# A change to a kernel

A Trainium2 kernel in raw Bass. Each change is traced through the code before it is run; then its result is given, and at the end why.

## The inputs

From the reference program:

~~~python
kernel_name = 'mk_seq_postln_d1_jaxref_r8_341154'
_drawn_inputs = setup_inputs
def setup_inputs(seed: int=0):
    np.random.seed(seed)
    _w = jnp.asarray
    def _L0_attn_setup():
        import jax, jax.numpy as jnp
        import numpy as np
        EMBED_DIM = 128
        NUM_HEADS = 16
        HEAD_DIM = EMBED_DIM // NUM_HEADS
        key = jax.random.key(seed)
        k1, k2, k3 = jax.random.split(key, 3)
        inputs = jax.random.normal(k1, (4, 256, EMBED_DIM), dtype=jnp.float32)
        rotation_params = jax.random.normal(k2, (NUM_HEADS, HEAD_DIM), dtype=jnp.float32)
        entangle_params = jax.random.normal(k3, (NUM_HEADS, HEAD_DIM), dtype=jnp.float32)
        return {'inputs': inputs, 'rotation_params': rotation_params, 'entangle_params': entangle_params}
    _L0_attn_in = _L0_attn_setup()
    def _L0_ffn_setup():
        import jax, jax.numpy as jnp
        import numpy as np
        DIM = 128
        def _reference_tuple_inner(x, W_r, W_k, W_v, mu_r, mu_k):
            B, T, C = x.shape
            x_prev = jnp.concatenate([jnp.zeros((B, 1, C), x.dtype), x[:, :-1, :]], axis=1)
            xr = mu_r * x + (1.0 - mu_r) * x_prev
            xk = mu_k * x + (1.0 - mu_k) * x_prev
            r = jax.nn.sigmoid(jnp.einsum('btc,dc->btd', xr, W_r))
            k = jnp.einsum('btc,dc->btd', xk, W_k)
            k_act = jnp.square(jax.nn.relu(k))
            out = r * jnp.einsum('btc,dc->btd', k_act, W_v)
            new_state = x[:, -1, :]
            return (out, new_state)
        key = jax.random.key(seed)
        ks = jax.random.split(key, 6)
        B, T, C = (8, 256, DIM)
        x = jax.random.normal(ks[0], (B, T, C), dtype=jnp.float32)
        s = 1.0 / np.sqrt(C)
        W_r = jax.random.uniform(ks[1], (C, C), jnp.float32, -s, s)
        W_k = jax.random.uniform(ks[2], (C, C), jnp.float32, -s, s)
        W_v = jax.random.uniform(ks[3], (C, C), jnp.float32, -s, s)
        mu_r = jax.random.uniform(ks[4], (C,), jnp.float32)
        mu_k = jax.random.uniform(ks[5], (C,), jnp.float32)
        return {'x': x, 'W_r': W_r, 'W_k': W_k, 'W_v': W_v, 'mu_r': mu_r, 'mu_k': mu_k}
    _L0_ffn_in = _L0_ffn_setup()
    _d = {'L0_attn_inputs': _L0_attn_in['inputs'], 'L0_attn_rotation_params': _L0_attn_in['rotation_params'], 'L0_attn_entangle_params': _L0_attn_in['entangle_params'], 'L0_ffn_W_r': _L0_ffn_in['W_r'], 'L0_ffn_W_k': _L0_ffn_in['W_k'], 'L0_ffn_W_v': _L0_ffn_in['W_v'], 'L0_ffn_mu_r': _L0_ffn_in['mu_r'], 'L0_ffn_mu_k': _L0_ffn_in['mu_k']}
    _x0 = _d['L0_attn_inputs']
    _d['L0_attn_inputs'] = jax.random.normal(jax.random.fold_in(jax.random.key(seed), 1), (2, 1024, 128), dtype=_x0.dtype)
    del _x0
    return _d
def setup_inputs(seed=0):
    import zlib
    import numpy as np
    out = dict(_drawn_inputs(seed))
    spreads = {}
    factors = {'L0_ffn_W_r': 3.117, 'L0_ffn_mu_r': 6.206}
    for name, (base, spread) in spreads.items():
        noise = np.random.default_rng([zlib.crc32(name.encode()), seed]).standard_normal(out[name].shape)
        drawn = base * np.exp(spread * noise) if base else spread * noise
        out[name] = jnp.asarray(drawn.astype(out[name].dtype))
    for name, factor in factors.items():
        out[name] = (out[name] * factor).astype(out[name].dtype)
    return out
~~~

## The kernel

This version passes the check below. Parts that the changes do not touch are left out, as marked.

~~~python
from contextlib import ExitStack
import concourse.bass as bass
from concourse import mybir
ALU = mybir.AluOpType
ACT = mybir.ActivationFunctionType
F32 = mybir.dt.float32
BF16 = mybir.dt.bfloat16
AX = mybir.AxisListType
def build_attention_ffn(
    nc: bass.Bass,
    x_in: bass.AP,
    rotation: bass.AP,
    entangle: bass.AP,
    W_r: bass.AP,
    W_k: bass.AP,
    W_v: bass.AP,
    mu_r: bass.AP,
    mu_k: bass.AP,
    out: bass.AP,
):
    B, T, C = x_in.shape
    H, D = rotation.shape
    P = 128
    GH = 4
    GPB = H // GH
    NG = B * GPB
    GC = GH * D
    NT = T // P
    HS2 = NT // 2
    HALF = T // 2
    BANK = 512
    PARTS = 3
    TERMS = PARTS * PARTS * D
    ROWS = TERMS + PARTS
    VW = 32
    SCALE = float(D) ** -0.5
    EPS = 1e-5
    STEPS = 2 * NT
    HS = NT
    LEAD = HS + 3
    FREE = STEPS - LEAD
    UNITS = 2
    GUNITS = UNITS * STEPS
    TURN1 = HS - 2
    TURN0 = STEPS - 2
    RING = 3
    FILLS = GH * STEPS + 2
    BUF = 3
    SLOADS = 3 * PARTS * PARTS
    MAXROWS = PARTS * 16
    PIECES = [(0, 4), (4, 4), (8, 4), (12, 2), (14, 2)]
    TC = BANK // C
    NC = B * NT // TC
    def fill_rank(n, unit, last=False):
        turned = (1 if unit >= GH * TURN1 else 0) + (1 if unit >= GH * TURN0 and not last else 0)
        return 1 + FILLS * n + unit + turned
    def turn_rank(n, which):
        return 1 + FILLS * n + (GH * TURN1 if which else GH * TURN0 + 1)
    def slot(rank):
        return rank % RING
    with ExitStack() as ctx:
        def sb(name, shape, dt):
            return ctx.enter_context(nc.sbuf_tensor(name, shape, dt))
        def psum(name, shape, dt):
            return ctx.enter_context(nc.psum_tensor(name, shape, dt))
        def sem(name):
            return ctx.enter_context(nc.semaphore(name))
        q_parts_dram = nc.dram_tensor("q_parts", (NG, PARTS, GC, T), BF16).ap()
        k_parts_dram = nc.dram_tensor("k_parts", (NG, PARTS, GC, T), BF16).ap()
        x_sb = sb("x_sb", [P, B * NT, C], F32)
        ident = sb("ident", [P, P], F32)
        ident_bf = sb("ident_bf", [P, P], BF16)
        columns = sb("columns", [P, 4], F32)
        qk_full = sb("qk_full", [P, 2 * B, T], F32)
        qk_rest = sb("qk_rest", [P, 2 * B, T], F32)
        qk_parts = sb("qk_parts", [P, 2 * B, PARTS, T], BF16)
        q_stack = sb("q_stack", [ROWS, BUF, 2, GH, HALF], BF16)
        k_stack = sb("k_stack", [ROWS, BUF, GH, T], BF16)
        v_aug = sb("v_aug", [P, BUF, NT, GH, VW], F32)
        neg_max = sb("neg_max", [P, 2, 16], F32)
        max_rest = sb("max_rest", [P, 2, 2, 16], F32)
        max_parts = sb("max_parts", [P, 2, P // 16, 16], BF16)
        no_max = sb("no_max", [P, 16], F32)
# ... lines 84 to 90 left out
        mean_var = sb("mean_var", [P, 2, B * NT, 2], F32)
        var_eps = sb("var_eps", [P, 2, B * NT], F32)
        rstd = sb("rstd", [P, 2, B * NT], F32)
        minus_half = sb("minus_half", [P, TC], F32)
        neg_mean_rstd = sb("neg_mean_rstd", [P, B * NT], F32)
        w_sb = sb("w_sb", [P, 3, C], F32)
        w_T = sb("w_T", [P, 5, C], F32)
        one_minus_mu = sb("one_minus_mu", [P, 2], F32)
        h_T = sb("h_T", [P, B, 1 + T], F32)
        by_tile = [t[:, 2 * i:2 * i + 2, :].rearrange("p b (t c) -> p (b t) c", c=C)
                   for t in (qk_full, qk_rest) for i in range(2)]
        o_sb, gate, z_sb = by_tile[0], by_tile[1], by_tile[2]
        k_act = by_tile[3].rearrange("p t c -> p (t c)")
        ring_ps = psum("ring_ps", [P, RING + 1, BANK], F32)
        max_ps = psum("max_ps", [P, 2, 2, BANK], F32)
        acc_ps = ring_ps[:, RING, :]
        x_landed = [sem(f"x_landed{i}") for i in range(4)]
        columns_landed = sem("columns_landed")
        w_landed = sem("w_landed")
        ident_steps = sem("ident_steps")
        ident_set = sem("ident_set")
        pool_ones_set = sem("pool_ones_set")
        ones_set = sem("ones_set")
        v_cleared = sem("v_cleared")
        x_turned = sem("x_turned")
        qk_scaled = sem("qk_scaled")
        dve_split = sem("dve_split")
        pool_split = sem("pool_split")
        parts_stored = [sem(f"parts_stored{i}") for i in range(3)]
        stack_landed = [sem(f"stack_landed{i}") for i in range(BUF)]
        max_row_landed = [sem(f"max_row_landed{i}") for i in range(2)]
        rows_ready = sem("rows_ready")
        max_taken = sem("max_taken")
        max_split = sem("max_split")
        v_staged = sem("v_staged")
        ring_filled = sem("ring_filled")
        ring_drained = sem("ring_drained")
        pv_done = sem("pv_done")
# ... lines 129 to 155 left out
        def turn_banks(unit):
            return max_ps[:, 1 if unit in (1, B * NT // 2 - 1) else 0, :, :]
        def mix_bank(p, which):
            tokens = PIECES[p][1] * P
            return ring_ps[:, 2 * (p - 3) + which, 0:tokens] if p >= 3 else max_ps[:, 1, which, 0:tokens]
        def act_tiles(p):
            first, count = PIECES[p]
            return range(first, first + (count if count > 2 else 1))
        def tiles_of(p):
            return slice(PIECES[p][0], sum(PIECES[p]))
        x_tiles = x_in.rearrange("b (t p) c -> p (b t) c", p=P)
        out_tiles = out.rearrange("b (t p) c -> p (b t) c", p=P)
        block = ctx.enter_context(nc.Block())
        @block.sync
        def _(sp):
            for i in range(NC):
                sp.dma_start(x_sb[:, TC * i:TC * (i + 1), :], x_tiles[:, TC * i:TC * (i + 1), :]).then_inc(x_landed[i], 16)
                if i == 0:
                    for c, w in enumerate((rotation, entangle)):
                        sp.dma_start(columns[:, c:c + 1], w.rearrange("h (d o) -> (h d) o", o=1)).then_inc(columns_landed, 16)
                    for c, w in enumerate((mu_r, mu_k)):
                        sp.dma_start(columns[:, 2 + c:3 + c], w.rearrange("(c o) -> c o", o=1)).then_inc(columns_landed, 16)
            for i, w in enumerate((W_r, W_k, W_v)):
                sp.dma_start(w_sb[:, i, :], w).then_inc(w_landed, 16)
            def store_parts(b, g, which):
                dram = (q_parts_dram, k_parts_dram)[which]
                stored = parts_stored[2 if b else min(g, 1)]
                sp.dma_start(dram[b * GPB + g].rearrange("p c t -> c p t"),
                             qk_parts[g * GC:(g + 1) * GC, 2 * b + which, :, :]).then_inc(stored, 16)
            def load_stack(n, buf):
                for a in range(PARTS):
                    for b in range(PARTS):
                        r = (a * PARTS + b) * D
                        sp.dma_start(k_stack[r:r + D, buf], k_parts_dram[n, a].rearrange("(h d) t -> d h t", d=D))\
                            .then_inc(stack_landed[buf], 16)
                        for half in range(2):
                            sp.dma_start(q_stack[r:r + D, buf, half], q_parts_dram[n, b, :, half * HALF:(half + 1) * HALF]
                                         .rearrange("(h d) t -> d h t", d=D)).then_inc(stack_landed[buf], 16)
            def store_max_rows(half, buf):
                sp.dma_start(q_stack[TERMS:ROWS, buf, half].rearrange("p h t -> p (h t)"),
                             max_turned[:, half, :]).then_inc(max_row_landed[half], 16)
            for which in range(2):
                sp.wait_ge(dve_split, 3 * (which + 1))
                store_parts(0, 0, which)
            for which in range(2):
                for g in range(1, GPB):
                    store_parts(0, g, which)
            sp.wait_ge(ones_set, 1)
            sp.wait_ge(pool_ones_set, BUF - 1)
            sp.wait_ge(parts_stored[0], 2 * 16)
            load_stack(0, 0)
            sp.wait_ge(parts_stored[1], 2 * (GPB - 1) * 16)
            load_stack(1, 1)
            sp.wait_ge(ring_drained, 1)
            store_max_rows(0, 0)
            sp.wait_ge(pool_split, 6)
            for which in range(2):
                for g in range(GPB):
                    store_parts(1, g, which)
            sp.wait_ge(parts_stored[2], 2 * GPB * 16)
            def group(n, j, load=True, last=False):
                if load:
                    sp.wait_ge(ring_filled, 1 + FILLS * n)
                    load_stack(n + 2, (j + 2) % BUF)
                sp.wait_ge(ring_drained, turn_rank(n, 1) + 1)
                store_max_rows(1, j % BUF)
                if not last:
                    sp.wait_ge(ring_drained, turn_rank(n, 0) + 1)
                    store_max_rows(0, (j + 1) % BUF)
            with sp.Fori(0, (NG - 2) // BUF) as k:
# ... lines 226 to 229 left out
            for p in range(len(PIECES)):
                sp.wait_ge(o_ready, sum(len(act_tiles(i)) for i in range(p + 1)))
                if len(act_tiles(p)) < PIECES[p][1]:
                    sp.wait_ge(dve_o_ready, sum(PIECES[i][1] - len(act_tiles(i)) for i in range(p + 1)))
                sp.dma_start(out_tiles[:, tiles_of(p), :], o_sb[:, tiles_of(p), :]).then_inc(out_stored, 16)
            sp.wait_ge(out_stored, len(PIECES) * 16)
        @block.tensor
        def _(pe):
            pe.wait_ge(ident_set, 2)
            for t in range(B * NT):
                if t % TC == 0:
                    pe.wait_ge(x_landed[t // TC], 16)
                tr = nc.tensor.transpose(ring_ps[:, t // TC, (t % TC) * P:(t % TC + 1) * P], x_sb[:, t, :], ident[:, :])
                if t % TC == TC - 1:
                    tr.then_inc(x_turned, 1)
            pe.wait_ge(w_landed, 3 * 16)
            for i in range(3):
                tr = nc.tensor.transpose(max_ps[:, 1, 1, i * P:(i + 1) * P], w_sb[:, i, :], ident[:, :])
            tr.then_inc(w_turned, 1)
            def max_unit(e, buf):
                tile, h = e // GH, e % GH
                for half in range(2):
                    mm = nc.tensor.matmul(max_ps[:, e % 2, half, :],
                                          q_stack[0:TERMS, buf, tile // HS2, h, tile % HS2 * P:(tile % HS2 + 1) * P],
                                          k_stack[0:TERMS, buf, h, half * HALF:(half + 1) * HALF],
                                          start=True, stop=True)
                mm.then_inc(rows_ready, 1)
            def turn_max(half, rank):
                nc.tensor.transpose(ring_ps[:, slot(rank), 0:P // 2].bitcast(BF16),
                                    max_parts[:, half, :, :].rearrange("p a r -> p (a r)"), ident_bf[:, :])\
                    .then_inc(ring_filled, 1)
            def score_tile(n, u, j, first, last):
                half, tile, h = u // (GH * HS), (u // GH) % NT, u % GH
                if not (first and u < RING - 1):
# ... lines 264 to 268 left out
            def weigh(n, s, j, last=False):
                tile = s % HS
                pe.wait_ge(ring_drained, fill_rank(n, GH * s + GH - 1, last) + 1)
                for h in range(GH):
                    mm = nc.tensor.matmul(ring_ps[VW * h:VW * (h + 1), RING, :],
                                          v_aug[:, j % BUF, tile, h, :], probs[:, s % 2, h, :],
                                          start=(tile == 0), stop=(tile == HS - 1), tile_position=(0, VW * h))
                mm.then_inc(pv_done, 1)
            def turn_attention(tile, groups=range(GPB)):
                unit, b, half = tile // 2, tile // NT, tile % NT // HS2
                if tile == 0:
                    pe.wait_ge(max_taken, NG * GUNITS)
                elif tile % 2 == 0 and unit >= 2:
                    pe.wait_ge(attn_scaled, 1 if unit == 2 else min(unit, B * NT // 2 - 2))
                pe.wait_ge(acc_saved, 2 * (GPB * b + groups[-1]) + half + 1)
                token = tile % NT * P
                for g in groups:
                    tr = nc.tensor.transpose(turn_banks(unit)[:, tile % 2, g * P:(g + 1) * P],
                                             attn_T[:, b * GPB + g, token:token + P], ident[:, :])
                if groups[-1] == GPB - 1:
                    tr.then_inc(attn_turned, 1)
            def turn_h(p):
                pe.wait_ge(h_ready, sum(PIECES[p]))
                if 0 < p < 3:
                    pe.wait_ge(gate_done, p)
                for t in range(PIECES[p][1]):
                    tr = nc.tensor.transpose(mix_bank(p, 0)[:, t * P:(t + 1) * P], h_sb[:, PIECES[p][0] + t, :], ident[:, :])
                tr.then_inc(h_turned, 1)
            def h_at(p, back, tile=None):
                b, token = PIECES[p][0] // NT, PIECES[p][0] % NT * P
                first = 1 + token - back + (tile or 0) * P
                return h_T[:, b, first:first + (PIECES[p][1] * P if tile is None else P)]
            def mix_k(p, shift):
                if shift == 0:
                    pe.wait_ge(h_copied, p + 1)
                    if p == 0:
                        pe.wait_ge(tail_set, 2)
                    elif p < 3:
                        pe.wait_ge(gated, p)
                nc.tensor.matmul(mix_bank(p, 1), w_T[:, 2 + shift, :], h_at(p, shift),
                                 start=(shift == 0), stop=(shift == 1)).then_inc(k_ready, 1)
            def mix_r(p, t):
                pe.wait_ge(h_copied, p + 1)
                r = mix_bank(p, 0)[:, t * C:(t + 1) * C]
                nc.tensor.matmul(r, h_at(p, 0, t), w_T[:, 0, :], start=True, stop=False)
                nc.tensor.matmul(r, h_at(p, 1, t), w_T[:, 1, :], start=False, stop=True).then_inc(r_ready, 1)
            def mix_out(p, pair):
                pe.wait_ge(k_act_done, p + 1)
                for t in (2 * pair, 2 * pair + 1):
                    token = (PIECES[p][0] + t) * P
                    mm = nc.tensor.matmul(mix_bank(p, 1)[:, t * C:(t + 1) * C], k_act[:, token:token + P],
                                          w_T[:, 4, :], start=True, stop=True)
                mm.then_inc(v_ready, 1)
            def beside_last_group(place):
                if place in (1, 2, 3, 4, 5, 6):
                    turn_attention(place - 1)
                elif place in (11, 13):
                    turn_attention(6 + (place - 11) // 2)
                elif place == 12:
                    turn_h(0)
                elif place in (15, 16):
                    mix_k(0, place - 15)
                elif 17 <= place < 21:
                    mix_r(0, place - 17)
                elif place in (21, 22):
                    mix_out(0, place - 21)
                elif place in (23, 24):
                    turn_attention(8 + place - 23)
                elif place == 25:
                    turn_h(1)
                elif place in (28, 29):
                    mix_k(1, place - 28)
                elif place in (30, 31):
                    turn_attention(10 + place - 30)
                elif 32 <= place < 36:
                    mix_r(1, place - 32)
                elif place in (36, 37):
                    mix_out(1, place - 36)
                elif place == 40:
                    turn_h(2)
                elif place in (43, 44):
                    mix_k(2, place - 43)
                elif 45 <= place < 49:
                    mix_r(2, place - 45)
                elif place in (49, 50):
                    mix_out(2, place - 49)
                elif place in (51, 52):
                    turn_attention(12 + place - 51, range(GPB - 1))
                elif place == 54:
                    pe.wait_ge(gate_done, 3)
                    pe.wait_ge(gated, 3)
                    turn_attention(14, range(GPB - 1))
                    turn_attention(15, range(GPB - 1))
            def group(n, j, next_loads, first=False, last=False):
                for s in range(STEPS):
                    if s % HS == 0:
                        pe.wait_ge(max_row_landed[s // HS], 16 * (n + 1))
                    if s == TURN1 or (s == TURN0 and not last):
                        half = 1 if s == TURN1 else 0
                        pe.wait_ge(max_split, 8 * n + (8 if half else 12))
                        pe.wait_ge(ring_drained, turn_rank(n, half) - (RING - 1))
                        turn_max(half, turn_rank(0, half))
                    ahead = s + LEAD
                    for part in range(UNITS):
                        for u in range(GH * s + 2 * part, GH * s + 2 * (part + 1)):
                            score_tile(n, u, j, first, last)
                            if last and s >= FREE:
                                beside_last_group((s - FREE) * (GH + 1) + u % GH)
                        if ahead < STEPS:
                            e = UNITS * ahead + part
                            pe.wait_ge(max_taken, GUNITS * n + e - 1)
                            max_unit(e, j % BUF)
                        elif not last:
                            e = UNITS * (ahead - STEPS) + part
                            if e == 0:
                                pe.wait_ge(stack_landed[(j + 1) % BUF], SLOADS * 16 * next_loads)
                            pe.wait_ge(max_taken, GUNITS * (n + 1) + e - 1)
                            max_unit(e, (j + 1) % BUF)
                    if s == 1:
                        pe.wait_ge(v_staged, n + 1)
                    if s % HS == 1 and not (first and s == 1):
                        pe.wait_ge(acc_saved, 2 * n + s // HS)
                    if s > 0:
                        weigh(n, s - 1, j, last)
                    elif not first:
                        weigh(n - 1, STEPS - 1, j - 1)
                    if last and s >= FREE:
                        beside_last_group((s - FREE) * (GH + 1) + GH)
            pe.wait_ge(qk_scaled, 2 * 2 * B)
            pe.wait_ge(w_scaled, 5)
            pe.wait_ge(stack_landed[0], SLOADS * 16)
            for e in range(UNITS * LEAD):
                if e == UNITS * (LEAD - 1):
                    pe.wait_ge(max_split, 4)
                    turn_max(0, 0)
                if e >= 2:
                    pe.wait_ge(max_taken, e - 1)
                max_unit(e, 0)
            group(0, 0, 1, first=True)
            with pe.Fori(0, (NG - 2) // BUF) as k:
                for j in range(1, BUF + 1):
                    group(k * BUF + j, j, k + ((j + 1) // BUF + 1))
            group(NG - 1, (NG - 1) % BUF, 0, last=True)
            weigh(NG - 1, STEPS - 1, (NG - 1) % BUF, last=True)
            for tile in range(PIECES[3][0], B * NT):
                turn_attention(tile, range(GPB - 1, GPB))
            turn_h(3)
            mix_k(3, 0)
            mix_k(3, 1)
            turn_h(4)
            mix_k(4, 0)
            mix_k(4, 1)
            for t in range(2):
                mix_r(3, t)
            mix_out(3, 0)
            for t in range(2):
                mix_r(4, t)
            mix_out(4, 0)
        @block.scalar
        def _(act):
            def scale_qk(b, which):
                x_T = ring_ps[:, 2 * b:2 * b + 2, :].rearrange("p k t -> p (k t)")
                nc.scalar.activation(qk_full[:, 2 * b + which, :], x_T, ACT.Identity,
                                     scale=columns[:, which:which + 1]).then_inc(qk_scaled, 1)
                nc.scalar.activation(qk_parts[:, 2 * b + which, 0, :], x_T, ACT.Identity,
                                     scale=columns[:, which:which + 1]).then_inc(qk_scaled, 1)
            act.wait_ge(columns_landed, 4 * 16)
            for b in range(B):
                act.wait_ge(x_turned, 2 * (b + 1))
                scale_qk(b, 0)
                scale_qk(b, 1)
            act.wait_ge(w_turned, 1)
            act.wait_ge(one_minus_set, 1)
            for i in range(2):
                turned = max_ps[:, 1, 1, i * P:(i + 1) * P]
                nc.scalar.activation(w_T[:, 2 * i, :], turned, ACT.Identity, scale=columns[:, 2 + i:3 + i]).then_inc(w_scaled, 1)
                nc.scalar.activation(w_T[:, 2 * i + 1, :], turned, ACT.Identity, scale=one_minus_mu[:, i:i + 1])\
                    .then_inc(w_scaled, 1)
            nc.scalar.activation(w_T[:, 4, :], max_ps[:, 1, 1, 2 * P:3 * P], ACT.Identity, scale=0.5).then_inc(w_scaled, 1)
            def copy_turned(half, rank):
                nc.scalar.activation(max_turned[:, half, :], ring_ps[0:MAXROWS, slot(rank), 0:P // 2].bitcast(BF16),
                                     ACT.Identity).then_inc(ring_drained, 1)
            def save_sums(n, half):
                act.wait_ge(pv_done, STEPS * n + HS * (half + 1))
                nc.scalar.activation(attn_T[:, n, half * HALF:(half + 1) * HALF], acc_ps, ACT.Identity).then_inc(acc_saved, 1)
            def copy_h(p):
                b, token = PIECES[p][0] // NT, PIECES[p][0] % NT * P
                act.wait_ge(h_turned, p + 1)
                nc.scalar.activation(h_T[:, b, 1 + token:1 + token + PIECES[p][1] * P], mix_bank(p, 0), ACT.Identity)\
                    .then_inc(h_copied, 1)
            def take_gate(p):
                act.wait_ge(r_ready, sum(PIECES[p]))
                nc.scalar.activation(gate[:, tiles_of(p), :].rearrange("p t c -> p (t c)"), mix_bank(p, 0), ACT.Tanh,
                                     scale=0.5).then_inc(gate_done, 1)
            def normalise_out(p):
                act.wait_ge(z_scale, p + 1)
                for t in act_tiles(p):
                    nc.scalar.activation(o_sb[:, t, :], z_sb[:, t, :], ACT.Identity,
                                         scale=rstd[:, 1, t:t + 1], bias=neg_mean_rstd[:, t:t + 1]).then_inc(o_ready, 1)
            def before_exponential(place):
                if place == 13:
# ... lines 470 to 480 left out
            def group(n, first=False, last=False):
                for s in range(STEPS):
                    if s == TURN1 or (s == TURN0 and not last):
                        half = 1 if s == TURN1 else 0
                        act.wait_ge(ring_filled, turn_rank(n, half) + 1)
                        copy_turned(half, turn_rank(0, half))
                    if not (first and s < 2):
                        act.wait_ge(pv_done, STEPS * n + s - 1)
                    for h in range(GH):
                        u = GH * s + h
                        if last and s >= FREE:
                            before_exponential((s - FREE) * (GH + 1) + h)
                        act.wait_ge(ring_filled, fill_rank(n, u, last) + 1)
                        nc.scalar.activation(probs[:, s % 2, h, :], ring_ps[:, slot(fill_rank(0, u, last)), :], ACT.Exp,
                                             scale=SCALE).then_inc(ring_drained, 1)
                    if s == 0 and not first:
                        save_sums(n - 1, 1)
                    if s == HS:
                        save_sums(n, 0)
            act.wait_ge(ring_filled, 1)
            copy_turned(0, 0)
            group(0, first=True)
# ... lines 503 to 511 left out
            take_gate(3)
            take_gate(4)
            normalise_out(3)
            normalise_out(4)
        @block.vector
        def _(dve):
            nc.vector.memset(k_stack[2 * VW:ROWS, 0, :, :], 1.0).then_inc(ones_set, 1)
            dve.wait_ge(columns_landed, 4 * 16)
            nc.vector.tensor_scalar(one_minus_mu[:, :], columns[:, 2:4], -1.0, 1.0, ALU.mult, ALU.add).then_inc(one_minus_set, 1)
            for i in range(2):
                dve.wait_ge(qk_scaled, 2 * (i + 1))
                nc.vector.tensor_tensor(qk_rest[:, i, :], qk_full[:, i, :], qk_parts[:, i, 0, :], ALU.subtract)\
                    .then_inc(dve_split, 1)
                dve.wait_ge(dve_split, 3 * i + 1)
                nc.vector.tensor_copy(qk_parts[:, i, 1, :], qk_rest[:, i, :]).then_inc(dve_split, 1)
                dve.wait_ge(dve_split, 3 * i + 2)
                nc.vector.tensor_tensor(qk_parts[:, i, 2, :], qk_rest[:, i, :], qk_parts[:, i, 1, :], ALU.subtract)\
                    .then_inc(dve_split, 1)
            def take_max(n, e):
                tile, h = e // GH, e % GH
                column = h * (NT // 2) + tile % (NT // 2)
                dve.wait_ge(rows_ready, GUNITS * n + e + 1)
                nc.vector.tensor_reduce(neg_max[:, tile // (NT // 2), column:column + 1],
                                        max_ps[:, e % 2, :, :].rearrange("p k t -> p (k t)"), AX.X, ALU.max,
                                        negate=True).then_inc(max_taken, 1)
            with dve.Fori(0, NG) as n:
                for e in range(GUNITS):
                    take_max(n, e)
            links = [0]
            def link(ins):
                links[0] += 1
                ins.then_inc(dve_linked, 1)
                dve.wait_ge(dve_linked, links[0])
            def scale_attention(unit):
                tiles = slice(2 * unit, 2 * unit + 2)
                heads = turn_banks(unit).rearrange("p t (h w) -> p t h w", w=VW)
                dve.wait_ge(attn_turned, 2 * (unit + 1))
                nc.vector.reciprocal(recip_sum[:, tiles, :], heads[:, :, :, D]).then_inc(sums_inverted, 1)
                dve.wait_ge(sums_inverted, unit + 1)
                nc.vector.tensor_tensor(y_sb[:, tiles, :].rearrange("p t (h d) -> p t h d", d=D), heads[:, :, :, 0:D],
                                        recip_sum[:, tiles, :].unsqueeze(3).to_broadcast([P, 2, H, D]), ALU.mult)\
                    .then_inc(attn_scaled, 1)
            def take_stats(norm, source, *pieces):
                for p in pieces:
                    for t in range(PIECES[p][0], sum(PIECES[p])):
                        nc.vector.bn_stats(stats[:, norm, t, :], source[:, t, :]).then_inc(stats_taken[norm], 1)
                for p in pieces:
                    dve.wait_ge(stats_taken[norm], sum(PIECES[p]))
                    for t in range(PIECES[p][0], sum(PIECES[p])):
                        nc.vector.bn_aggr(mean_var[:, norm, t, :], stats[:, norm, t, :]).then_inc(averaged[norm], 1)
                for p in pieces:
                    dve.wait_ge(averaged[norm], sum(PIECES[p]))
                    nc.vector.tensor_scalar(var_eps[:, norm, tiles_of(p)], mean_var[:, norm, tiles_of(p), 1], EPS, None, ALU.add)\
                        .then_inc(eps_added[norm], 1)
            def h_stats(*pieces):
                for p in pieces:
                    dve.wait_ge(attn_scaled, sum(PIECES[p]) // 2)
                    y = y_sb[:, tiles_of(p), :]
                    nc.vector.tensor_tensor(y, y, x_sb[:, tiles_of(p), :], ALU.add).then_inc(x_added, 1)
                dve.wait_ge(x_added, pieces[-1] + 1)
                take_stats(0, y_sb, *pieces)
            def norm_h(p):
                dve.wait_ge(rstd_ready[0], p + 1)
                for t in range(PIECES[p][0], sum(PIECES[p])):
                    nc.vector.tensor_scalar(h_sb[:, t, :], y_sb[:, t, :], mean_var[:, 0, t, 0:1],
                                            rstd[:, 0, t:t + 1], ALU.subtract, ALU.mult).then_inc(h_ready, 1)
            def square_k(p):
                first = PIECES[p][0] * P
                dve.wait_ge(k_ready, 2 * (p + 1))
                k = k_act[:, first:first + PIECES[p][1] * P]
                link(nc.vector.tensor_scalar(k, mix_bank(p, 1), 0.0, None, ALU.max))
                nc.vector.tensor_tensor(k, k, k, ALU.mult).then_inc(k_act_done, 1)
# ... lines 584 to 594 left out
            def z_bias(p):
                dve.wait_ge(rstd_ready[1], p + 1)
                nc.vector.scalar_tensor_tensor(out=neg_mean_rstd[:, tiles_of(p)], in0=mean_var[:, 1, tiles_of(p), 0], scalar=-1.0,
                                               in1=rstd[:, 1, tiles_of(p)], op0=ALU.mult, op1=ALU.mult).then_inc(z_scale, 1)
            def normalise_out(p):
                t = PIECES[p][0] + 1
                nc.vector.tensor_scalar(o_sb[:, t, :], z_sb[:, t, :], mean_var[:, 1, t, 0:1],
                                        rstd[:, 1, t:t + 1], ALU.subtract, ALU.mult).then_inc(dve_o_ready, 1)
# ... lines 603 to 637 left out
        def _(pool):
            nc.gpsimd.memset(ident[:, :], 0.0).then_inc(ident_steps, 1)
            nc.gpsimd.memset(ident_bf[:, :], 0.0).then_inc(ident_steps, 1)
            pool.wait_ge(ident_steps, 2)
            for m in (ident, ident_bf):
                nc.gpsimd.affine_select(out=m[:, :], in_=m[:, :], compare_op=ALU.not_equal, fill=1.0, base=0,
                                        pattern=[[-1, P]], channel_multiplier=1).then_inc(ident_set, 1)
            pool.wait_ge(ident_set, 2)
            for buf in range(1, BUF):
                nc.gpsimd.memset(k_stack[2 * VW:ROWS, buf, :, :], 1.0).then_inc(pool_ones_set, 1)
            pool.wait_ge(pool_ones_set, BUF - 1)
            nc.gpsimd.memset(max_parts[:, :, :, :], 0.0).then_inc(v_cleared, 1)
            nc.gpsimd.memset(no_max[:, :], 0.0).then_inc(v_cleared, 1)
            nc.gpsimd.memset(v_aug[:, :, :, :, :], 0.0).then_inc(v_cleared, 1)
            pool.wait_ge(v_cleared, 3)
            nc.gpsimd.memset(v_aug[:, :, :, :, D:D + 1], 1.0).then_inc(v_cleared, 1)
            pool.wait_ge(v_cleared, 4)
            def stage_v(n, buf):
                src = x_sb[:, :, :].rearrange("p (b t) (g c) -> p b t g c", b=B, g=GPB)[:, n // GPB, :, n % GPB, :]
                nc.gpsimd.tensor_copy(v_aug[:, buf, :, :, 0:D], src.rearrange("p t (h d) -> p t h d", d=D)).then_inc(v_staged, 1)
            def split_max(n, half):
                done = 8 * n + 4 * half
                pool.wait_ge(max_taken, GUNITS * n + GUNITS // 2 * (half + 1))
                nc.gpsimd.tensor_tensor(max_parts[:, half, 0, :], neg_max[:, half, :], no_max[:, :], ALU.add).then_inc(max_split, 1)
                pool.wait_ge(max_split, done + 1)
                nc.gpsimd.tensor_tensor(max_rest[:, half, 0, :], neg_max[:, half, :], max_parts[:, half, 0, :], ALU.subtract)\
                    .then_inc(max_split, 1)
                pool.wait_ge(max_split, done + 2)
                nc.gpsimd.tensor_tensor(max_parts[:, half, 1, :], max_rest[:, half, 0, :], no_max[:, :], ALU.add).then_inc(max_split, 1)
                pool.wait_ge(max_split, done + 3)
                nc.gpsimd.tensor_tensor(max_parts[:, half, 2, :], max_rest[:, half, 0, :], max_parts[:, half, 1, :], ALU.subtract)\
                    .then_inc(max_split, 1)
            for i in range(NC):
                pool.wait_ge(x_landed[i], 16)
            stage_v(0, 0)
            for i in range(2):
                pool.wait_ge(qk_scaled, 2 * (2 + i + 1))
                nc.gpsimd.tensor_tensor(qk_rest[:, 2 + i, :], qk_full[:, 2 + i, :], qk_parts[:, 2 + i, 0, :], ALU.subtract)\
                    .then_inc(pool_split, 1)
                pool.wait_ge(pool_split, 3 * i + 1)
                nc.gpsimd.tensor_copy(qk_parts[:, 2 + i, 1, :], qk_rest[:, 2 + i, :]).then_inc(pool_split, 1)
                pool.wait_ge(pool_split, 3 * i + 2)
                nc.gpsimd.tensor_tensor(qk_parts[:, 2 + i, 2, :], qk_rest[:, 2 + i, :], qk_parts[:, 2 + i, 1, :], ALU.subtract)\
                    .then_inc(pool_split, 1)
            split_max(0, 0)
            def group(n, j):
                split_max(n, 1)
                stage_v(n + 1, (j + 1) % BUF)
                split_max(n + 1, 0)
            with pool.Fori(0, (NG - 2) // BUF) as k:
                for j in range(BUF):
                    group(k * BUF + j, j)
            group(NG - 2, (NG - 2) % BUF)
            split_max(NG - 1, 1)
            nc.gpsimd.memset(h_T[:, :, 0:1], 0.0).then_inc(tail_set, 1)
            nc.gpsimd.memset(minus_half[:, :], -0.5).then_inc(tail_set, 1)
            pool.wait_ge(tail_set, 2)
            def take_rstd(norm, p):
                pool.wait_ge(eps_added[norm], p + 1)
                nc.gpsimd.tensor_tensor(rstd[:, norm, tiles_of(p)], var_eps[:, norm, tiles_of(p)],
                                        minus_half[:, 0:PIECES[p][1]], ALU.pow).then_inc(rstd_ready[norm], 1)
# ... lines 699 to 708 left out
_INS = ["L0_attn_inputs", "L0_attn_rotation_params", "L0_attn_entangle_params", "L0_ffn_W_r", "L0_ffn_W_k",
        "L0_ffn_W_v", "L0_ffn_mu_r", "L0_ffn_mu_k"]
def kernel(**inputs):
# ... lines 712 to 717 left out
    for name in _INS:
        a = _np.ascontiguousarray(inputs[name])
        arrays[f"in_{name}_dram"] = a
        args.append(nc.dram_tensor(f"in_{name}_dram", a.shape, _mybir.dt.from_np(a.dtype), kind="ExternalInput").ap())
    shape = inputs["L0_attn_inputs"].shape
    args.append(nc.dram_tensor("out_dram", shape, _mybir.dt.float32, kind="ExternalOutput").ap())
# ... lines 724 to 727 left out
~~~

## The check

Each version is built for the chip and then run in the instruction-level simulator with its race detector on. The run must end, and the outputs must be finite and agree with the reference within bounds. A version can fail by a data race, a semaphore race, a deadlock, NaN or inf, wrong values, a read of memory that it has not written, or a refusal by the build. The simulator fills memory that was never written with NaN and refuses most reads of bytes that still belong to an earlier tile.

## Change 1, to the kernel above

~~~diff
--- before.py
+++ after.py
@@ -46,7 +46,7 @@
     RING = 3
     FILLS = GH * STEPS + 2
     BUF = 3
-    SLOADS = 3 * PARTS * PARTS
+    SLOADS = 3 * PARTS
     MAXROWS = PARTS * 16
     PIECES = [(0, 4), (4, 4), (8, 4), (12, 2), (14, 2)]
     TC = BANK // C
@@ -65,13 +65,12 @@
             return ctx.enter_context(nc.psum_tensor(name, shape, dt))
         def sem(name):
             return ctx.enter_context(nc.semaphore(name))
-        q_parts_dram = nc.dram_tensor("q_parts", (NG, PARTS, GC, T), BF16).ap()
-        k_parts_dram = nc.dram_tensor("k_parts", (NG, PARTS, GC, T), BF16).ap()
+        q_parts_dram = nc.dram_tensor("q_parts", (B, PARTS, D, 2, H, HALF), BF16).ap()
+        k_parts_dram = nc.dram_tensor("k_parts", (B, PARTS, D, H, T), BF16).ap()
         x_sb = sb("x_sb", [P, B * NT, C], F32)
         ident = sb("ident", [P, P], F32)
         ident_bf = sb("ident_bf", [P, P], BF16)
         columns = sb("columns", [P, 4], F32)
-        qk_full = sb("qk_full", [P, 2 * B, T], F32)
         qk_rest = sb("qk_rest", [P, 2 * B, T], F32)
         qk_parts = sb("qk_parts", [P, 2 * B, PARTS, T], BF16)
         q_stack = sb("q_stack", [ROWS, BUF, 2, GH, HALF], BF16)
@@ -97,13 +96,15 @@
         w_T = sb("w_T", [P, 5, C], F32)
         one_minus_mu = sb("one_minus_mu", [P, 2], F32)
         h_T = sb("h_T", [P, B, 1 + T], F32)
-        by_tile = [t[:, 2 * i:2 * i + 2, :].rearrange("p b (t c) -> p (b t) c", c=C)
-                   for t in (qk_full, qk_rest) for i in range(2)]
-        o_sb, gate, z_sb = by_tile[0], by_tile[1], by_tile[2]
-        k_act = by_tile[3].rearrange("p t c -> p (t c)")
+        gate = sb("gate", [P, B * NT, C], F32)
+        o_sb = sb("o_sb", [P, B * NT, C], F32)
+        z_sb = qk_rest[:, 0:B, :].rearrange("p b (t c) -> p (b t) c", c=C)
+        k_act = qk_rest[:, B:2 * B, :].rearrange("p b t -> p (b t)")
         ring_ps = psum("ring_ps", [P, RING + 1, BANK], F32)
         max_ps = psum("max_ps", [P, 2, 2, BANK], F32)
         acc_ps = ring_ps[:, RING, :]
+        def turned_x(b):
+            return ring_ps[:, 2 * b:2 * b + 2, :].rearrange("p k t -> p (k t)")
         x_landed = [sem(f"x_landed{i}") for i in range(4)]
         columns_landed = sem("columns_landed")
         w_landed = sem("w_landed")
@@ -113,10 +114,15 @@
         ones_set = sem("ones_set")
         v_cleared = sem("v_cleared")
         x_turned = sem("x_turned")
-        qk_scaled = sem("qk_scaled")
-        dve_split = sem("dve_split")
-        pool_split = sem("pool_split")
-        parts_stored = [sem(f"parts_stored{i}") for i in range(3)]
+        x_turned_again = sem("x_turned_again")
+        first_parts = sem("first_parts")
+        rests_taken = sem("rests_taken")
+        second_parts = sem("second_parts")
+        third_parts = sem("third_parts")
+        pool_third_parts = sem("pool_third_parts")
+        early_stored = sem("early_stored")
+        first_group_stored = sem("first_group_stored")
+        parts_stored = [sem(f"parts_stored{i}") for i in range(B)]
         stack_landed = [sem(f"stack_landed{i}") for i in range(BUF)]
         max_row_landed = [sem(f"max_row_landed{i}") for i in range(2)]
         rows_ready = sem("rows_ready")
@@ -170,49 +176,66 @@
         def _(sp):
             for i in range(NC):
                 sp.dma_start(x_sb[:, TC * i:TC * (i + 1), :], x_tiles[:, TC * i:TC * (i + 1), :]).then_inc(x_landed[i], 16)
-                if i == 0:
+                if i == NC // B - 1:
                     for c, w in enumerate((rotation, entangle)):
                         sp.dma_start(columns[:, c:c + 1], w.rearrange("h (d o) -> (h d) o", o=1)).then_inc(columns_landed, 16)
                     for c, w in enumerate((mu_r, mu_k)):
                         sp.dma_start(columns[:, 2 + c:3 + c], w.rearrange("(c o) -> c o", o=1)).then_inc(columns_landed, 16)
             for i, w in enumerate((W_r, W_k, W_v)):
                 sp.dma_start(w_sb[:, i, :], w).then_inc(w_landed, 16)
-            def store_parts(b, g, which):
-                dram = (q_parts_dram, k_parts_dram)[which]
-                stored = parts_stored[2 if b else min(g, 1)]
-                sp.dma_start(dram[b * GPB + g].rearrange("p c t -> c p t"),
-                             qk_parts[g * GC:(g + 1) * GC, 2 * b + which, :, :]).then_inc(stored, 16)
+            def store_part(b, which, part, stored, heads=(0, H)):
+                first, end = heads
+                source = qk_parts[first * D:end * D, 2 * b + which, part, :]
+                if which == 1:
+                    sp.dma_start(k_parts_dram[b, part, :, first:end, :].rearrange("d h t -> h d t"), source).then_inc(stored, 16)
+                else:
+                    for half in range(2):
+                        sp.dma_start(q_parts_dram[b, part, :, half, first:end, :].rearrange("d h t -> h d t"),
+                                     source[:, half * HALF:(half + 1) * HALF]).then_inc(stored, 16)
+            def load_k_rows(n, buf, a):
+                source = k_parts_dram.rearrange("b a d (g h) t -> b g a d (h t)", h=GH)[n // GPB, n % GPB, a]
+                sp.dma_start(k_stack[a * PARTS * D:(a + 1) * PARTS * D, buf].rearrange("r h t -> r (h t)"),
+                             source.unsqueeze(1).to_broadcast([D, PARTS, GH * T])).then_inc(stack_landed[buf], 16)
+            def load_q_rows(n, buf, a):
+                by_group = q_parts_dram.rearrange("b part d half (g h) t -> b g half d part (h t)", h=GH)
+                for half in range(2):
+                    source = by_group[n // GPB, n % GPB, half]
+                    sp.dma_start(q_stack[a * PARTS * D:(a + 1) * PARTS * D, buf, half].rearrange("r h t -> r (h t)"), source)\
+                        .then_inc(stack_landed[buf], 16)
             def load_stack(n, buf):
                 for a in range(PARTS):
-                    for b in range(PARTS):
-                        r = (a * PARTS + b) * D
-                        sp.dma_start(k_stack[r:r + D, buf], k_parts_dram[n, a].rearrange("(h d) t -> d h t", d=D))\
-                            .then_inc(stack_landed[buf], 16)
-                        for half in range(2):
-                            sp.dma_start(q_stack[r:r + D, buf, half], q_parts_dram[n, b, :, half * HALF:(half + 1) * HALF]
-                                         .rearrange("(h d) t -> d h t", d=D)).then_inc(stack_landed[buf], 16)
+                    load_k_rows(n, buf, a)
+                    load_q_rows(n, buf, a)
             def store_max_rows(half, buf):
                 sp.dma_start(q_stack[TERMS:ROWS, buf, half].rearrange("p h t -> p (h t)"),
                              max_turned[:, half, :]).then_inc(max_row_landed[half], 16)
+            for part, made in ((0, first_parts), (1, second_parts)):
+                for which in range(2):
+                    sp.wait_ge(made, which + 1)
+                    store_part(0, which, part, early_stored if which else first_group_stored)
             for which in range(2):
-                sp.wait_ge(dve_split, 3 * (which + 1))
-                store_parts(0, 0, which)
-            for which in range(2):
-                for g in range(1, GPB):
-                    store_parts(0, g, which)
+                sp.wait_ge(third_parts, which + 1)
+                store_part(0, which, 2, first_group_stored, (0, GH))
             sp.wait_ge(ones_set, 1)
             sp.wait_ge(pool_ones_set, BUF - 1)
-            sp.wait_ge(parts_stored[0], 2 * 16)
-            load_stack(0, 0)
-            sp.wait_ge(parts_stored[1], 2 * (GPB - 1) * 16)
+            sp.wait_ge(early_stored, 2 * 16)
+            for a in range(PARTS - 1):
+                load_k_rows(0, 0, a)
+            sp.wait_ge(first_group_stored, 7 * 16)
+            load_k_rows(0, 0, PARTS - 1)
+            for a in range(PARTS):
+                load_q_rows(0, 0, a)
+            for which in range(2):
+                store_part(0, which, 2, parts_stored[0], (GH, H))
+            sp.wait_ge(parts_stored[0], 3 * 16)
             load_stack(1, 1)
+            for part, made in ((0, first_parts), (1, second_parts), (2, pool_third_parts)):
+                for which in range(2):
+                    sp.wait_ge(made, which + (1 if part == 2 else 3))
+                    store_part(1, which, part, parts_stored[1])
             sp.wait_ge(ring_drained, 1)
             store_max_rows(0, 0)
-            sp.wait_ge(pool_split, 6)
-            for which in range(2):
-                for g in range(GPB):
-                    store_parts(1, g, which)
-            sp.wait_ge(parts_stored[2], 2 * GPB * 16)
+            sp.wait_ge(parts_stored[1], 9 * 16)
             def group(n, j, load=True, last=False):
                 if load:
                     sp.wait_ge(ring_filled, 1 + FILLS * n)
@@ -242,6 +265,10 @@
                 tr = nc.tensor.transpose(ring_ps[:, t // TC, (t % TC) * P:(t % TC + 1) * P], x_sb[:, t, :], ident[:, :])
                 if t % TC == TC - 1:
                     tr.then_inc(x_turned, 1)
+                if t == NT - 1:
+                    for i in range(NT):
+                        tr = nc.tensor.transpose(max_ps[:, 0, i // TC, (i % TC) * P:(i % TC + 1) * P], x_sb[:, i, :], ident[:, :])
+                    tr.then_inc(x_turned_again, 1)
             pe.wait_ge(w_landed, 3 * 16)
             for i in range(3):
                 tr = nc.tensor.transpose(max_ps[:, 1, 1, i * P:(i + 1) * P], w_sb[:, i, :], ident[:, :])
@@ -394,7 +421,8 @@
                         weigh(n - 1, STEPS - 1, j - 1)
                     if last and s >= FREE:
                         beside_last_group((s - FREE) * (GH + 1) + GH)
-            pe.wait_ge(qk_scaled, 2 * 2 * B)
+            pe.wait_ge(first_parts, 2 * B)
+            pe.wait_ge(rests_taken, 2 * B)
             pe.wait_ge(w_scaled, 5)
             pe.wait_ge(stack_landed[0], SLOADS * 16)
             for e in range(UNITS * LEAD):
@@ -413,9 +441,9 @@
             for tile in range(PIECES[3][0], B * NT):
                 turn_attention(tile, range(GPB - 1, GPB))
             turn_h(3)
+            turn_h(4)
             mix_k(3, 0)
             mix_k(3, 1)
-            turn_h(4)
             mix_k(4, 0)
             mix_k(4, 1)
             for t in range(2):
@@ -426,17 +454,20 @@
             mix_out(4, 0)
         @block.scalar
         def _(act):
-            def scale_qk(b, which):
-                x_T = ring_ps[:, 2 * b:2 * b + 2, :].rearrange("p k t -> p (k t)")
-                nc.scalar.activation(qk_full[:, 2 * b + which, :], x_T, ACT.Identity,
-                                     scale=columns[:, which:which + 1]).then_inc(qk_scaled, 1)
-                nc.scalar.activation(qk_parts[:, 2 * b + which, 0, :], x_T, ACT.Identity,
-                                     scale=columns[:, which:which + 1]).then_inc(qk_scaled, 1)
+            def first_part(b, which):
+                nc.scalar.activation(qk_parts[:, 2 * b + which, 0, :], turned_x(b), ACT.Identity,
+                                     scale=columns[:, which:which + 1]).then_inc(first_parts, 1)
+            def second_part(b, which):
+                act.wait_ge(rests_taken, 2 * b + which + 1)
+                nc.scalar.activation(qk_parts[:, 2 * b + which, 1, :], qk_rest[:, 2 * b + which, :], ACT.Identity)\
+                    .then_inc(second_parts, 1)
             act.wait_ge(columns_landed, 4 * 16)
             for b in range(B):
                 act.wait_ge(x_turned, 2 * (b + 1))
-                scale_qk(b, 0)
-                scale_qk(b, 1)
+                first_part(b, 0)
+                first_part(b, 1)
+                second_part(b, 0)
+                second_part(b, 1)
             act.wait_ge(w_turned, 1)
             act.wait_ge(one_minus_set, 1)
             for i in range(2):
@@ -518,15 +549,22 @@
             nc.vector.memset(k_stack[2 * VW:ROWS, 0, :, :], 1.0).then_inc(ones_set, 1)
             dve.wait_ge(columns_landed, 4 * 16)
             nc.vector.tensor_scalar(one_minus_mu[:, :], columns[:, 2:4], -1.0, 1.0, ALU.mult, ALU.add).then_inc(one_minus_set, 1)
-            for i in range(2):
-                dve.wait_ge(qk_scaled, 2 * (i + 1))
-                nc.vector.tensor_tensor(qk_rest[:, i, :], qk_full[:, i, :], qk_parts[:, i, 0, :], ALU.subtract)\
-                    .then_inc(dve_split, 1)
-                dve.wait_ge(dve_split, 3 * i + 1)
-                nc.vector.tensor_copy(qk_parts[:, i, 1, :], qk_rest[:, i, :]).then_inc(dve_split, 1)
-                dve.wait_ge(dve_split, 3 * i + 2)
-                nc.vector.tensor_tensor(qk_parts[:, i, 2, :], qk_rest[:, i, :], qk_parts[:, i, 1, :], ALU.subtract)\
-                    .then_inc(dve_split, 1)
+            def take_rest(b, which):
+                dve.wait_ge(first_parts, which + 1 if b == 0 else 2 * B)
+                x_T = max_ps[:, 0, :, :].rearrange("p k t -> p (k t)") if b == 0 else turned_x(b)
+                nc.vector.scalar_tensor_tensor(out=qk_rest[:, 2 * b + which, :], in0=x_T, scalar=columns[:, which:which + 1],
+                                               in1=qk_parts[:, 2 * b + which, 0, :], op0=ALU.mult, op1=ALU.subtract)\
+                    .then_inc(rests_taken, 1)
+            dve.wait_ge(x_turned_again, 1)
+            for which in range(2):
+                take_rest(0, which)
+            for which in range(2):
+                dve.wait_ge(second_parts, which + 1)
+                dve.wait_ge(rests_taken, which + 1)
+                nc.vector.tensor_tensor(qk_parts[:, which, 2, :], qk_rest[:, which, :], qk_parts[:, which, 1, :], ALU.subtract)\
+                    .then_inc(third_parts, 1)
+            for which in range(2):
+                take_rest(1, which)
             def take_max(n, e):
                 tile, h = e // GH, e % GH
                 column = h * (NT // 2) + tile % (NT // 2)
@@ -670,15 +708,11 @@
             for i in range(NC):
                 pool.wait_ge(x_landed[i], 16)
             stage_v(0, 0)
-            for i in range(2):
-                pool.wait_ge(qk_scaled, 2 * (2 + i + 1))
-                nc.gpsimd.tensor_tensor(qk_rest[:, 2 + i, :], qk_full[:, 2 + i, :], qk_parts[:, 2 + i, 0, :], ALU.subtract)\
-                    .then_inc(pool_split, 1)
-                pool.wait_ge(pool_split, 3 * i + 1)
-                nc.gpsimd.tensor_copy(qk_parts[:, 2 + i, 1, :], qk_rest[:, 2 + i, :]).then_inc(pool_split, 1)
-                pool.wait_ge(pool_split, 3 * i + 2)
-                nc.gpsimd.tensor_tensor(qk_parts[:, 2 + i, 2, :], qk_rest[:, 2 + i, :], qk_parts[:, 2 + i, 1, :], ALU.subtract)\
-                    .then_inc(pool_split, 1)
+            for which in range(2):
+                pool.wait_ge(second_parts, 2 + which + 1)
+                pool.wait_ge(rests_taken, 2 + which + 1)
+                nc.gpsimd.tensor_tensor(qk_parts[:, 2 + which, 2, :], qk_rest[:, 2 + which, :], qk_parts[:, 2 + which, 1, :],
+                                        ALU.subtract).then_inc(pool_third_parts, 1)
             split_max(0, 0)
             def group(n, j):
                 split_max(n, 1)
~~~

### Trace

1. Hunks in order:
   - `SLOADS` goes from 27 to 9.
   - The DRAM scratch shapes change, and `qk_full` goes.
   - `gate` and `o_sb` become own tensors; `z_sb` and `k_act` stay views of `qk_rest`; `turned_x` is added.
   - Semaphores `qk_scaled`, `dve_split`, `pool_split` and three `parts_stored` are replaced.
   - The SP prologue has new stores and loads, and `store_max_rows(0, 0)` comes later.
   - PE gets a second transpose of batch 0 into `max_ps[:, 0]` and new prologue waits; `turn_h(4)` moves before `mix_k(3, 0)`.
   - ACT makes first and second parts, DVE makes rests and batch 0 third parts, Pool makes batch 1 third parts.

2. Constants: B=2, T=1024, H=16, D=8, NT=8, NC=4, TERMS=72, ROWS=75. `qk_full` took 4*1024*4 = 16384 bytes per partition; `gate` and `o_sb` take 8192 each. Growth is zero. Semaphores grow by a net three.

3. Do stack rows of q and k still pair? The k source is `[d, (h t)]`, then `unsqueeze(1).to_broadcast([D, PARTS, GH * T])`, so row 24a+3d+p holds k part a, dim d. The q source is `half d part (h t)`, so row 24a+3d+p holds q part p, dim d. For a=1, d=2, p=1 both are row 31: k part 1 dim 2 against q part 1 dim 2. All nine products per d appear once. Rows 72 to 74 keep their ones and maxima, because loads end at row 71.

4. Are the DMA shapes and addresses right? Destination `[24, 4096]` meets source `[8, 3, 4096]`: 98304 elements each. Differing shapes with equal counts already occur in `store_max_rows`, [3, 2048] against [48, 128]. The k stores of all heads send 128 SBUF partitions to `h d t` of [16, 8, 1024]; partition h*8+d agrees with the `"h (d o) -> (h d) o"` layout of `columns`. The SBUF side steps partitions in dim 0 only, as the Trainium skill's DMA page demands, and only sources repeat elements. In q, h has stride 512 and t runs 512, so `(h t)` merges; in k the stride is 1024 over 1024. Runtime `n // GPB` and `n % GPB` are already index forms in `stage_v`, inside a Pool `Fori`.

5. Counts of the store semaphores. Parts 0 and 1 of q give 2+2 to `first_group_stored`; those of k give 1+1 to `early_stored`. Part 2 for heads 0 to 3 gives 2+1, so `first_group_stored` totals 7, matching `7 * 16`. Heads 4 to 15 of part 2 give 3 to `parts_stored[0]`. Batch 1 gives 3 per part, 9 in all. Each wait asks for the complete total, so no partial count from another DMA can meet it, which is the danger that the skill's DMA page describes.

6. Does any load read DRAM before it is written? `load_k_rows(0, 0, 0)` and `(…, 1)` follow `early_stored` 32. K part 2 and all q rows of group 0 follow 112. `load_stack(1, 1)` needs heads 4 to 7: parts 0 and 1 are whole by then, and part 2 follows `parts_stored[0]` 48. Group 2 loads later still. Group 4, the first of batch 1, follows `parts_stored[1]` 144. The load of k part 2 heads 0 to 3 is in flight beside the store of heads 4 to 15. These interleave per d (4096 elements read, then 12288 written) but share no byte.

7. Stack loads: three k plus six q DMAs give 9*16 on `stack_landed[0]`, equal to `SLOADS * 16`; `load_stack` also gives nine. `next_loads` multiplies the same unit. The memsets of rows 64 to 74 precede the loads by `ones_set` and `pool_ones_set`.

8. PSUM in the prologue. PE fills ring banks 0 and 1, raises `x_turned` to 2, then fills `max_ps[:, 0, 0..1]` from tiles 0 to 7, whose landings it has waited for. ACT reads ring 0 and 1; DVE reads `max_ps[:, 0]` after `x_turned_again`. PE goes on to ring 2 and 3 and to `max_ps[:, 1, 1]`, all different banks. For batch 1, could DVE and ACT meet on ring 2 or 3? `take_rest(1, ·)` waits `first_parts` for `2 * B` = 4, so both ACT reads are finished; that wait also carries the PE writes through ACT's `x_turned` 4. Reuse by `max_unit` and `turn_max` follows `first_parts` 4, `rests_taken` 4 and `w_scaled` 5, covering every reader.

9. Values and legality. `scalar_tensor_tensor` forms x*scale minus part 0: one PSUM input, one bf16 SBUF input, an fp32 pointer scalar, all starting at partition 0. `columns` has landed by the DVE wait for 64. ACT rounds the rest to bf16; DVE or Pool subtracts it. `third_parts` follows `second_parts` which+1 and the engine's own `rests_taken` which+1. Pool reads only SBUF, with waits for 3 and 4.

10. Is there a cycle in the prologue? ACT: first 1, first 2, then waits rest 1. DVE: rests 1 and 2 need first 1 and 2 plus PE's transposes. ACT gives second 1 and 2, then first 3 and 4 after `x_turned` 4, which PE gives unconditionally. DVE does the thirds, then rests 3 and 4. ACT gives second 3 and 4; Pool follows with its thirds. SP waits for these before `ring_drained` 1; none of them needs max rows. PE then needs stack 0, already issued, and `max_split` 4, which Pool gives after its thirds and DVE's maxima. PE's wait for `max_row_landed` comes only in `group`. It drains.

11. Aliases. `z_sb` covers `qk_rest[0:2]`, read by ACT and DVE; DVE waited for `second_parts` 2. `k_act` covers `qk_rest[2:4]`, read by ACT and Pool. Its DVE writes come behind `second_parts` to Pool, `max_split` to PE, and `rows_ready` or `k_ready` to DVE. `gate` and `o_sb` no longer overlay anything.

12. The tail move. `turn_h(4)` writes `mix_bank(4, 0)`, ring bank 2, tokens 0 to 255; the final `weigh` has waited for all exponentials to drain it. It asks for `h_ready` 16. Would DVE hold `norm_h(4)` until `square_k(3)`? That would deadlock, as `square_k(3)` needs `mix_k(3, 1)`, now behind `turn_h(4)`. The DVE tail calls are in lines left out. `h_stats(*pieces)` accepts several pieces, but the printed lines do not fix the order. On ACT, `h_copied` 4 needs only `h_turned` 4, and both gates follow in the printed lines. This stays unproven either way.

13. Old names: no printed line still uses `qk_scaled`, `dve_split`, `pool_split`, `qk_full` or `by_tile`.

14. Weighing: every printed count, bank and layout agrees. The riskiest new access is DVE's read of `turned_x(1)` beside ACT, closed by `first_parts` at `2 * B`. The residual risk is the unprinted DVE tail order against the earlier `turn_h(4)`. The forecast is a pass.

Verdict before the run: it passes the check (chance of passing: 84 in 100).

### Result

The version passed the check.

## Why change 1 passed

A near version failed with a data race:

~~~text
PsumBankConflict: PSUM bank conflict (core 0): DVE READ(ring_ps) and the earlier Activation READ(ring_ps) both use PSUM bank 0, partitions 0-31, and nothing orders them: the earlier instruction is Activation instruction #2 and engine DVE is only synchronized with Activation instructions through #1.
Prior Instruction I-2786 : ACT Activation out=[dt.bfloat16@qk_parts_set+3072:[[12288, 128], [1, 1024]]] in=[dt.float32@ring_ps_set:[[2048, 128], [1, 1024]], 0, dt.float32@columns_set+1:[[4, 128], [1, 1]], 0] func=ActivationFunctionType.Identity  update:S[first_parts]++1
[cut]
~~~

From that version to this one:

~~~diff
--- before.py
+++ after.py
@@ -115,4 +115,5 @@
         v_cleared = sem("v_cleared")
         x_turned = sem("x_turned")
+        x_turned_again = sem("x_turned_again")
         first_parts = sem("first_parts")
         rests_taken = sem("rests_taken")
@@ -265,4 +266,8 @@
                 if t % TC == TC - 1:
                     tr.then_inc(x_turned, 1)
+                if t == NT - 1:
+                    for i in range(NT):
+                        tr = nc.tensor.transpose(max_ps[:, 0, i // TC, (i % TC) * P:(i % TC + 1) * P], x_sb[:, i, :], ident[:, :])
+                    tr.then_inc(x_turned_again, 1)
             pe.wait_ge(w_landed, 3 * 16)
             for i in range(3):
@@ -546,8 +551,10 @@
             nc.vector.tensor_scalar(one_minus_mu[:, :], columns[:, 2:4], -1.0, 1.0, ALU.mult, ALU.add).then_inc(one_minus_set, 1)
             def take_rest(b, which):
-                dve.wait_ge(first_parts, 2 * b + which + 1)
-                nc.vector.scalar_tensor_tensor(out=qk_rest[:, 2 * b + which, :], in0=turned_x(b), scalar=columns[:, which:which + 1],
+                dve.wait_ge(first_parts, which + 1 if b == 0 else 2 * B)
+                x_T = max_ps[:, 0, :, :].rearrange("p k t -> p (k t)") if b == 0 else turned_x(b)
+                nc.vector.scalar_tensor_tensor(out=qk_rest[:, 2 * b + which, :], in0=x_T, scalar=columns[:, which:which + 1],
                                                in1=qk_parts[:, 2 * b + which, 0, :], op0=ALU.mult, op1=ALU.subtract)\
                     .then_inc(rests_taken, 1)
+            dve.wait_ge(x_turned_again, 1)
             for which in range(2):
                 take_rest(0, which)
~~~

The riskiest spot is the second PSUM reader of the turned inputs. DVE's `take_rest` and ACT's `first_part` both need x transposed, and ACT issues two activations per batch over it.

The near version had `dve.wait_ge(first_parts, 2 * b + which + 1)` and `in0=turned_x(b)`. `take_rest(0, 0)` could start after one increment, while `first_part(0, 1)` still read ring banks 0 and 1. The message matches: ACT instruction #2 writes `qk_parts_set+3072`, which is index 1, part 0, and DVE was synchronized only through #1 on bank 0.

Here batch 0 reads `max_ps[:, 0, :, :]`, filled by a second set of transposes and guarded by `dve.wait_ge(x_turned_again, 1)`, so the wait `which + 1` only has to order the SBUF operand `qk_parts`. Batch 1 still reads `turned_x(b)` but waits for `2 * B` = 4, after ACT's last read of the turned inputs in those banks. PE reuses the banks only after `first_parts` 4 and `rests_taken` 4.

The rule is that two engines may not be in one bank and quadrant unordered, reads included. The message applies it, and the Trainium skill's PSUM page states it for the chip, where it raises `PSUM_COLLISION`; no chip run is shown.

The trace in hindsight. The forecast was right. Step 8 decided it: it named the banks each engine reads and closed the DVE and ACT meeting with `first_parts` at `2 * B`, and batch 0 with `x_turned_again`. Step 2 is false in "Semaphores grow by a net three": six go (`qk_scaled`, `dve_split`, `pool_split`, three `parts_stored`) and ten come (eight named ones and two `parts_stored`), so the net is four. Step 12 left the DVE tail order open because those lines are left out; the pass settles in the simulator that the earlier `turn_h(4)` makes no cycle there. Step 13 covers printed lines only, and the build's success settles the rest.

To carry over. When a change makes a second engine read a PSUM bank and quadrant that another engine reads, check that its wait covers every read there by the other engine that is not ordered after it, not only the one that produced its SBUF operand; otherwise check that it reads a copy in other banks or quadrants.
